# Modulated transformer block with banded softmax attention and gated channel mixing

A Trainium2 kernel in raw Bass, and a series of changes to it. Each change is traced through the code, then its result is given.

The schedule tables fit four batches of 512 rows, so `NB` is 8, `NG` is 2, `NGROUPS` is 8 and `STEPS` is 64; a group is half of one batch's heads, and each step is one block of 64 keys. PE runs score products, transposes and projections into PSUM slots. ACT takes exponentials and splits queries and keys into bf16 parts, DVE does statistics and maxima, Pool splits the maxima and adds the output bias, and `sp` moves most data. Each engine has one program with a fixed order, and every crossing between engines is ordered by a counting semaphore such as `pv_done`, `parts_set`, `biased` or the per-slot `slot_full`. Row maxima of a group are split, turned, copied to `max_rows` and placed by DMA into `q_ops` before the exponential scores that read them are computed.

## The inputs

The reference program's inputs, by name, type and shape:

~~~text
L0_attn_x: float32 [4, 512, 128]
L0_attn_Wq: float32 [128, 128]
L0_attn_bq: float32 [128]
L0_attn_Wk: float32 [128, 128]
L0_attn_bk: float32 [128]
L0_attn_Wv: float32 [128, 128]
L0_attn_bv: float32 [128]
L0_attn_Wo: float32 [128, 128]
L0_attn_bo: float32 [128]
L0_ffn_W_r: float32 [128, 128]
L0_ffn_W_k: float32 [128, 128]
L0_ffn_W_v: float32 [128, 128]
L0_ffn_mu_r: float32 [128]
L0_ffn_mu_k: float32 [128]
L0_c: float32 [4, 128]
L0_wmod: float32 [128, 768]
~~~

## The kernel

This version passes the check below. Parts that the changes do not touch are left out, as marked.

~~~python
import struct
from contextlib import ExitStack
import concourse.bass as bass
from concourse import mybir
F32 = mybir.dt.float32
BF16 = mybir.dt.bfloat16
ACT = mybir.ActivationFunctionType
ALU = mybir.AluOpType
AX = mybir.AxisListType
P = 128
EPS = 1e-5
GATE_FLOOR = 0.25
MASKED = -1e30
ONES = struct.unpack("<f", struct.pack("<I", 0x3F803F80))[0]
def adaln_block(nc, x, Wq, bq, Wk, bk, Wv, bv, Wo, bo, W_r, W_k, W_v, mu_r, mu_k, c, wmod, out):
    B, S, E = x.shape
    D = 8
    NT = S // P
    BLK = 64
    NB = S // BLK
    REACH = P // BLK
    WIN = 2 * REACH + 1
    PAIRS = E // D // 2
    GP = 4
    NG = PAIRS // GP
    NGROUPS = B * NG
    STEPS = NGROUPS * NB
    PARTS = 3
    PRODUCTS = [(0, 0), (0, 1), (0, 2), (1, 0), (1, 1), (2, 0)]
    MAX_ROW = len(PRODUCTS)
    VW = 32
    RING = 4
    LAG = 1
    UNITS = GP * NB // 2
    WARM = 20, 7, 5, 42
    WARM_BETWEEN = 2
    WARM_ROWS = 3
    OPENING = UNITS - 1
    CAUGHT_UP = [[(UNITS - 1, UNITS), (UNITS + 1,)], [(UNITS + 2,), (UNITS + 3,)], [(UNITS + 6,), (UNITS + 7,)]]
    BETWEEN = UNITS + 4, UNITS + 5
    assert E == P and S % P == 0 and NG * GP == PAIRS and GP * VW == P
    STATS, DEVIATION, NORMAL, NORMAL_END, TURN, Q, K, V, Q_END, K_END = range(10)
    PREPARE_AT = {2: [9, 11, 12, 13, 14, 15, 16, 17, 17, 18], 3: [15, 16, 19, 20, 22, 23, 24, 25, 26, 27]}
    (COLUMNS, SPREAD, SIZE, FLOOR, SPREAD_END, SIZE_END, FLOOR_END, BIAS, TURN_WEIGHTS, GATED, FOLD, FOLD_END) = range(12)
    GATES_AT = [2, 3, 4, 5, 6, 7, 8, 9, 9, 15, 28, 29]
    OUT_TURN, OUT, STATS2, DEVIATION2, NORMAL2, NORMAL2_END, TURN2, MIX_GATE, MIX_KEY, GATE, KEY, SQUARE, VALUE, SUM = range(14)
    FINISH_AT = {0: [20, 21, 22, 23, 24, 24, 27, 28, 31, 30, 33, 33, 35, 36],
                 1: [36, 37, 38, 39, 40, 40, 43, 44, 47, 46, 49, 49, 52, 53],
                 2: [51, 53, 55, 55, 56, 56, 57, 58, 58, 60, 61, 61, 63, 64]}
    MOVES_AT = {1: [(1, Q, 1), (2, K, 1), (3, Q_END, 1), (4, K_END, 1)],
                2: [(15, Q, 0), (16, K, 0), (18, Q_END, 0), (19, K_END, 0), (20, Q, 1), (21, K, 1), (22, Q_END, 1), (23, K_END, 1)],
                3: [(24, Q, 0), (25, K, 0), (27, Q_END, 0), (28, K_END, 0), (29, Q, 1), (30, K, 1), (31, Q_END, 1), (32, K_END, 1)]}
    COPIES_AT = {2: 9, 3: 23}
    ROWS_FROM = 3 * P
    HALF = NT // 2
    FINISHES = [(0, 0, NT), (1, 0, NT), (2, 0, NT), (3, 0, HALF), (3, HALF, NT)]
    HURRIED = B - 2
    TAIL = [(3, OUT_TURN), (3, OUT), (4, OUT_TURN), (3, STATS2), (3, DEVIATION2), (4, OUT), (4, STATS2), (4, DEVIATION2),
            (3, NORMAL2), (3, TURN2), (4, NORMAL2), (3, GATE), (4, TURN2), (3, KEY), (3, SQUARE), (4, GATE), (4, KEY),
            (4, SQUARE), (3, VALUE), (3, SUM), (4, VALUE), (4, SUM)]
    WARM_END = {(4, OUT): 14, (3, TURN2): 4}
    TILES_TO = [NT, 2 * NT, 3 * NT, 3 * NT + HALF, 4 * NT]
    ctx = ExitStack()
    with ctx:
        def sb(name, shape, dt=F32):
            return ctx.enter_context(nc.sbuf_tensor(name, shape, dt))
        def sem(name):
            return ctx.enter_context(nc.semaphore(name))
# ... lines 69 to 125 left out
        ps = ctx.enter_context(nc.psum_tensor("ps", [P, 4, 2, 512], F32))
# ... lines 127 to 134 left out
        MIX, SMALL, COPIES = 4 * 16, 5 * 16, 4 * 16
        MOVES = len(PRODUCTS) * 16
        OUTS = len(FINISHES) * 16
        slot_full = [sem(f"slot_full{n}") for n in range(4)]
        PLACE = {}
# ... lines 140 to 161 left out
        def full(*key):
            slot, bank, count = PLACE[key]
            return slot_full[slot], count
        def bank_of(*key):
            slot, bank, count = PLACE[key]
            return ps[:, slot, bank, :]
# ... lines 168 to 172 left out
        def group(n):
            return divmod(n, NG)
        def max_units(s, half):
            if s < len(CAUGHT_UP):
                return list(CAUGHT_UP[s][half])
            return [u for u in (UNITS + 4 + 2 * (s - 1) + half,) if u < NGROUPS * UNITS]
        def split_at(s):
            return [(n, h) for n in range(1, NGROUPS) for h in range(2) if s == NB * (n - 1) + 3 + 4 * h]
        def turned_at(s, half):
            return [(n, h) for n, h in split_at(s - 1) if half == ((n, h) == (NGROUPS - 1, 1))]
        def opening_at(q):
            return {2: [TURN], 5: [V], 11: [Q], 12: [K]}.get(q, [])
        def preparing_at(s):
            return [(1, Q_END)] * (s == 0) + [(1, K_END)] * (s == 1) + [(b, stage) for b, steps in PREPARE_AT.items() for stage, at in enumerate(steps) if s == at]
        def moving_at(s):
            return [(b, stage, g) for b, moves in MOVES_AT.items() for at, stage, g in moves if s == at]
        def gating_at(s):
            return [stage for stage, at in enumerate(GATES_AT) if s == at]
        def finishing_at(s):
            return [(f, stage) for f, steps in FINISH_AT.items() for stage, at in enumerate(steps) if s == at]
        def normalised_at(s):
            found = [(n, 0, NT) for n in range(NGROUPS - 1) if s == NB * (n + 1) + 2]
            return found + [(NGROUPS - 1, 0, HALF)] * (s == STEPS - 1)
        def ended_at(s):
            n, i = divmod(s, NB)
            if n == NGROUPS - 1 and i == NB // 2 - 1 + REACH:
                return [(n, 0, HALF)]
            return [(n, HALF if n == NGROUPS - 1 else 0, NT)] * (i == NB - 1)
        FULL_HIGH = slice(1, WIN, WIN - 2), slice(0, 3, 2)
        LOW_HIGH = slice(0, WIN, WIN - 1), slice(1, 3)
        LOW_FULL = slice(0, WIN - 1, WIN - 2), slice(1, 4, 2)
        LOW, HIGH = (slice(0, 1), slice(1, 2)), (slice(WIN - 1, WIN), slice(2, 3))
# ... lines 205 to 212 left out
        def pe_program():
# ... lines 214 to 222 left out
            def unit(*key):
                slot = units[0] % 3
                units[0] += 1
                return ps[:, slot, :, :], place(key, slot, (0, 1))
            def bank(*key, at=(3, 0), roomy=False):
                slot, n = divmod(spare[0] % 6, 2) if roomy else at
                spare[0] += roomy
                return ps[:, slot, n, :], place(key, slot, (n,))
            def keep_warm(times, to):
                for t in range(times):
                    pe.transpose(to[:, 0:P], identF[:, :], identF[:, :])
            def turn_first(b, at=(3, 0)):
                pe.wait_ge(xn_set, NT * (b + 1))
                to, filled = bank("xnT", b, at=at)
                for t in range(NT):
                    e = pe.transpose(to[:, t * P:(t + 1) * P], first_norm(b)[2][:, t, :], identF[:, :])
                e.then_inc(filled)
            def project(b, k, at=(3, 0)):
                if k == 0:
                    pe.wait_ge(hT_set, b + 1)
# ... lines 243 to 245 left out
                pe.matmul(to, wqk[:, k, :], hT[:, b % 2, :], start=True, stop=True).then_inc(filled)
            def project_v(b, at=(3, 0)):
                if b == 0:
                    pe.wait_ge(v_w_in, 16)
# ... lines 250 to 256 left out
            def prepare(b, stage):
                if stage == TURN:
                    turn_first(b)
                elif stage in (Q, K):
                    project(b, stage - Q, at=(3, 1) if (b, stage) == (1, K) else (3, 0))
                elif stage == V:
                    project_v(b)
# ... lines 264 to 269 left out
            def max_scores(q):
                n, u = divmod(q, UNITS)
                b, g = group(n)
                i2, pp = divmod(u, GP)
                if q == 0:
                    pe.wait_ge(band_set, 6)
                    pe.wait_ge(identB_set, 1)
                if u == 0:
                    pe.wait_ge(q_in[b][g], MOVES)
                    pe.wait_ge(k_in[b][g], MOVES)
                    if b:
                        pe.wait_ge(copied_in[b], COPIES)
                to, filled = unit("max", q)
                if 2 < q < OPENING and not opening_at(q):
                    keep_warm(WARM_BETWEEN, to[:, 0, 3 * P:4 * P])
                for j in range(2):
                    i = 2 * i2 + j
                    for m in range(2):
                        masked_in_place(to, m, j, FULL_HIGH if i == 0 else LOW_FULL if i == NB - 1 else edges(i))
                for j in range(2):
                    i = 2 * i2 + j
                    lo, hi, c0, c1 = window(i)
                    for m in range(2):
                        half_rows = slice(BLK * m, BLK * (m + 1))
                        e = pe.matmul(to[BLK * j:BLK * (j + 1), m, c0:c1],
                                      q_ops[b][half_rows, GP * g + pp, BLK * i:BLK * (i + 1)],
                                      k_ops[b][half_rows, GP * g + pp, BLK * lo:BLK * hi], start=False, stop=True,
                                      skip_group_check=True)
                e.then_inc(filled)
# ... lines 299 to 302 left out
            def exp_scores(s, half):
                n, i = divmod(s, NB)
                b, g = group(n)
                lo, hi, c0, c1 = window(i)
                for blk in range(NB // 2):
                    if half == 0 and i == max(2 * blk - REACH, 0):
                        pe.wait_ge(max_in[n][blk], 16)
                to, filled = unit("exp", s, half)
                for j in range(2):
                    for m in range(2):
                        masked_in_place(to, m, j, edges(i))
                for j in range(2):
                    for m in range(2):
                        half_rows = slice(BLK * m, BLK * (m + 1))
                        e = pe.matmul(to[BLK * j:BLK * (j + 1), m, c0:c1],
                                      k_ops[b][half_rows, GP * g + 2 * half + j, BLK * i:BLK * (i + 1)],
                                      q_ops[b][half_rows, GP * g + 2 * half + j, BLK * lo:BLK * hi], start=False, stop=True,
                                      skip_group_check=True)
                for n, h in turned_at(s, half):
                    e = turn_maxima(n, h, to[:, 0, ROWS_FROM:])
                    PLACE["rows", n, h] = PLACE["exp", s, half]
                e.then_inc(filled)
            def weighted_sums(s):
                n, i = divmod(s, NB)
                b, g = group(n)
                lo, hi, c0, c1 = window(i)
                pe.wait_ge(probs_set, 2 * (s + 1))
                if i == 0:
                    if g == 0:
                        pe.wait_ge(v1_set, b + 1)
                        if b == 0:
                            pe.wait_ge(hi_set, 6)
                    if n:
                        pe.wait_ge(sums_out, n)
                if n == NGROUPS - 1 and i == NB // 2 + REACH:
                    pe.wait_ge(sums_out, NGROUPS)
                for pp in range(GP):
                    e = pe.matmul(ps_sum[VW * pp:VW * (pp + 1), BLK * lo:BLK * hi], vals[b][:, i, GP * g + pp, :],
                                  probs[:, s % RING, pp, c0:c1], start=(i == 0), stop=(i == NB - 1),
                                  skip_group_check=True)
                e.then_inc(pv_done)
            def normalise(n, t0, t1):
                pe.wait_ge(sums_out, n + 1 + (t0 > 0))
                to, filled = bank("sums", n, t0, roomy=t0 > 0)
                for t in range(t0, t1):
                    e = pe.transpose(to[:, t * P:(t + 1) * P], sums_T[:, n % 2, t * P:(t + 1) * P], identF[:, :])
                e.then_inc(filled)
            def gate(stage):
                if stage == COLUMNS:
                    pe.wait_ge(wmod_rest_in, 16)
                    to, filled = bank("mod2")
                    for k, j in enumerate((3, 4)):
                        e = pe.matmul(to[:, k * B:(k + 1) * B], wmod_sb[:, j * E:(j + 1) * E], siluT[:, :], start=True, stop=True)
                    e.then_inc(filled)
                elif stage in (SPREAD, SPREAD_END):
                    k = (stage - SPREAD) // (SPREAD_END - SPREAD)
                    to, filled = bank("gates", k)
                    for t in range(2):
                        b = 2 * k + t
                        e = pe.matmul(to[:, t * 2 * E:(t + 1) * 2 * E], siluT[:, b:b + 1].to_broadcast([P, P]),
                                      wmod_sb[:, :].rearrange("p (k e) -> p k e", k=6)[:, 2::3, :], start=True, stop=True)
                    e.then_inc(filled)
                elif stage == TURN_WEIGHTS:
                    pe.wait_ge(mix_in, MIX)
                    to, filled = bank("mixes")
                    for k in range(3):
                        e = pe.transpose(to[:, k * E:(k + 1) * E], w_in[:, 4 + k, :], identF[:, :])
                    e.then_inc(filled)
            def finish(f, stage):
# ... lines 372 to 393 left out
                elif stage == GATE:
                    pe.wait_ge(h2_set, f + 1)
                    if f == 0:
                        pe.wait_ge(wT_set, 3)
                    if b < B - 1:
                        pe.wait_ge(mixed_set, 2 * f + 1)
# ... lines 400 to 459 left out
            for s in range(STEPS + LAG):
# ... lines 461 to 472 left out
                    exp_scores(s, 1)
                for b, stage in preparing_at(s):
                    prepare(b, stage)
                for stage in gating_at(s):
                    gate(stage)
                for f, stage in finishing_at(s):
                    finish(f, stage)
                for n, t0, t1 in normalised_at(s):
                    normalise(n, t0, t1)
                for q in max_units(s, 1):
                    max_scores(q)
                if s >= LAG:
                    weighted_sums(s - LAG)
            finish(*TAIL[0])
            normalise(NGROUPS - 1, HALF, NT)
            for f, stage in TAIL[1:]:
                finish(f, stage)
                keep_warm(WARM_END.get((f, stage), 0), ps_sum)
        def act_program():
            def modulated(b):
                if b == 0:
                    act.wait_ge(modT_set, 2)
# ... lines 495 to 497 left out
                act.activation(hT[:, b % 2, :], bank_of("xnT", b), ACT.Identity, bias=modT[:, 0, b:b + 1],
                               scale=modT[:, 1, b:b + 1]).then_inc(hT_set)
            def split_first(b, k):
                if k == 0 and b == 0:
                    act.wait_ge(cols_set, 2)
                if k == 0 and b:
                    act.wait_ge(rest_set, 2 * b)
                if k == 0 and b == 1:
                    act.wait_ge(lo_set, 2)
                if k == 0 and b >= 2:
                    for g in range(NG):
                        act.wait_ge(q_in[b - 2][g], MOVES)
                        act.wait_ge(k_in[b - 2][g], MOVES)
                act.wait_ge(*full("qk", b, k))
                bias, made = cols[:, k:k + 1], bank_of("qk", b, k)
                if b:
                    act.activation(qk32[:, k, :], made, ACT.Identity, bias=bias).then_inc(hi_set)
                act.activation(qk_parts_of[b % 2][:, k, 0, :], made, ACT.Identity, bias=bias).then_inc(hi_set)
            def split_second(b, k):
                act.wait_ge(rest_set, 2 * b + k + 1)
                act.copy(qk_parts_of[b % 2][:, k, 1, :], qk_rest[:, k, :]).then_inc(mid_set)
            def values(b):
                act.wait_ge(vals_set, 2 * (b + 1))
                act.wait_ge(*full("v", b))
                act.copy(vals[b][0:BLK, :, :, 0:D],
                         bank_of("v", b)[0:BLK, :].rearrange("p (i h d) -> p i h d", i=NB, d=D)).then_inc(v0_set)
                if b < 2:
                    act.copy(vals[b][BLK:P, :, :, 16:16 + D],
                             bank_of("v", b)[BLK:P, :].rearrange("p (i h d) -> p i h d", i=NB, d=D)).then_inc(v1_set)
            def prepare(b, stage):
                if stage == TURN:
                    modulated(b)
                elif stage in (Q, K):
                    split_first(b, stage - Q)
                elif stage == V:
                    values(b)
                elif stage in (Q_END, K_END):
                    split_second(b, stage - Q_END)
            def move_maxima(n, h):
                if n:
                    for blk in (2 * h, 2 * h + 1):
                        act.wait_ge(max_in[n - 1][blk], 16)
                act.wait_ge(*full("rows", n, h))
                act.copy(max_rows[:, h, :], bank_of("rows", n, h)[0:2 * PARTS * GP * NB // 4, ROWS_FROM:ROWS_FROM + P // 2].bitcast(BF16)).then_inc(rows_out)
            def exp_scores(s, half):
                lo, hi, c0, c1 = window(s % NB)
                if s >= RING and half == 0:
                    act.wait_ge(pv_done, s - RING + 1)
                act.wait_ge(*full("exp", s, half))
                act.activation(probs[:, s % RING, half::2, c0:c1], slot_of("exp", s, half)[:, :, c0:c1], ACT.Exp).then_inc(probs_set)
            def sums(n, t0, t1, s):
                if n >= 2:
                    act.wait_ge(*full("sums", n - 2, 0))
                act.wait_ge(pv_done, s + 1)
                act.copy(sums_T[:, n % 2, P * t0:P * t1], ps_sum[:, P * t0:P * t1]).then_inc(sums_out)
            def gate(stage):
                if stage == TURN_WEIGHTS:
                    act.wait_ge(cols_set, 5)
                    act.wait_ge(*full("mixes"))
                    act.copy(wT[:, 4, :], bank_of("mixes")[:, 2 * E:3 * E]).then_inc(wT_set)
                    for k in range(2):
                        act.copy(wT[:, 5 + k, :], bank_of("mixes")[:, k * E:(k + 1) * E]).then_inc(wT_set)
                elif stage in (FOLD, FOLD_END):
                    k = (stage - FOLD) // (FOLD_END - FOLD)
                    act.wait_ge(wT_set, 3)
                    for before in range(2):
                        act.activation(wT[:, 2 * k + before, :], wT[:, 5 + k, :], ACT.Identity,
                                       scale=cols[:, 3 + k + 2 * before:4 + k + 2 * before]).then_inc(wT_set)
            def finish(f, stage):
                b, t0, t1 = FINISHES[f]
                ts, columns = slice(t0, t1), slice(P * t0, P * t1)
                before = min(f - 1, 2)
                if stage == OUT_TURN:
                    if f:
                        act.wait_ge(*full("wo", before))
                    act.wait_ge(*full("o", f))
                    act.activation(o_T[:, columns], bank_of("o", f)[:, columns], ACT.Identity, bias=cols[:, 2:3],
                                   scale=2.0).then_inc(oT_set)
                elif stage == TURN2:
                    if f == 0:
                        act.wait_ge(h2_zero, 1)
                        act.wait_ge(mod2_set, 2)
                    else:
                        act.wait_ge(mixed_set, 2 * min(f, B - 1))
                    act.wait_ge(*full("xn2T", f))
                    act.activation(h2[:, 1 + P * t0:1 + P * t1], bank_of("xn2T", f)[:, columns], ACT.Identity,
                                   bias=modT[:, 2, b:b + 1], scale=modT[:, 3, b:b + 1]).then_inc(h2_set)
                elif stage == GATE:
                    if f:
                        act.wait_ge(y_set, before + 1)
                    act.wait_ge(*full("r", f))
                    act.activation(gate_r[:, ts, :].rearrange("p t e -> p (t e)"), bank_of("r", f)[:, columns], ACT.Tanh,
                                   scale=0.5).then_inc(r_set)
                elif stage == KEY:
                    if f:
                        act.wait_ge(x2_set, before + 1)
                    act.wait_ge(*full("k2", f))
                    act.activation(k_relu[:, columns], bank_of("k2", f)[:, columns], ACT.Relu).then_inc(relu_set)
                elif stage == SQUARE:
                    if f:
                        act.wait_ge(*full("v2", before))
                    act.wait_ge(relu_set, f + 1)
                    act.square(k_sq[:, columns], k_relu[:, columns]).then_inc(sq_set)
            act.dma_start(c_sb[:, :], c).then_inc(c_in, 16)
            act.wait_ge(half_set, 3)
            act.activation(warm[:, :], minus_half[:, 0:1], ACT.Exp)
            act.wait_ge(c_in, 16)
            act.activation(c_tmp[:, 0, :], c_sb[:, :], ACT.Tanh, scale=0.5).then_inc(c_tanh)
            act.copy(words(q_ops[0][:, :, :]), zero_col.to_broadcast([P, PAIRS * S // 2])).then_inc(q0_cleared)
            act.copy(words(k_ops[0][:, :, :]), ones_col.to_broadcast([P, PAIRS * S // 2])).then_inc(k0_cleared)
            act.wait_ge(small_in, SMALL)
            act.copy(rows_turned[:, :].rearrange("r (a d p) -> r a d p", p=GP, d=D),
                     rows[0:2, :].rearrange("r (a p d) -> r a d p", p=GP, d=D)).then_inc(turned_set)
            modulated(0)
            split_first(0, 0)
            split_first(0, 1)
            split_second(0, 0)
            split_second(0, 1)
            values(0)
            act.copy(vals[1][:, :, :, :].rearrange("p i h w -> p (i h w)"),
                     zero_col.to_broadcast([P, NB * PAIRS * VW])).then_inc(vals1_cleared)
            for q in range(OPENING):
                for stage in opening_at(q):
                    prepare(1, stage)
                if q == UNITS // 2:
                    move_maxima(0, 0)
                    place_maxima(act, 0, 0)
            for s in range(STEPS + LAG + 1):
                if s < STEPS:
                    exp_scores(s, 0)
                if s == 1:
                    move_maxima(0, 1)
                    place_maxima(act, 0, 1)
                for n, h in turned_at(s, 0):
                    move_maxima(n, h)
                for n, t0, t1 in ended_at(s - LAG - 1) if s > LAG else []:
# ... lines 634 to 647 left out
        def dve_program():
            steps = [0]
            def step(instruction):
                instruction.then_inc(dve_steps)
                steps[0] += 1
            def deviation(source, at, u, mv, made):
                for t, tile in zip(at, source):
                    step(dve.bn_stats(stats[:, u, t, :], xt[:, tile, :]))
                dve.wait_ge(dve_steps, steps[0])
                for t in at:
                    dve.bn_aggr(mv[:, t, :], stats[:, u, t, :]).then_inc(made)
            def first_deviation(b, t0, t1):
# ... lines 660 to 665 left out
                deviation(range(NT * b + t0, NT * b + t1), range(t0, t1), 0, mv, var_set)
            def normal(tiles, at, mv, rs, to, made):
                for t, tile in zip(at, tiles):
                    dve.tensor_scalar(to[:, t, :], xt[:, tile, :], mv[:, t, 0:1], rs[:, t:t + 1],
                                      ALU.subtract, ALU.mult).then_inc(made)
            def first_normal(b):
                dve.wait_ge(rstd_set, b + 1)
                mv, rs, to = first_norm(b)
                normal(range(NT * b, NT * (b + 1)), range(NT), mv, rs, to, xn_set)
            def rest_of(k):
                dve.wait_ge(hi_set, k + 1)
                dve.scalar_tensor_tensor(qk_rest[:, k, :], bank_of("qk", 0, k), cols[:, k:k + 1],
                                         qk_parts_of[0][:, k, 0, :], ALU.add, ALU.subtract).then_inc(rest_set)
            def low_of(k):
                dve.wait_ge(mid_set, k + 1)
# ... lines 681 to 686 left out
            def prepare(b, stage):
                if stage in (STATS, DEVIATION):
                    first_deviation(b, HALF * (stage - STATS), HALF * (stage - STATS + 1))
# ... lines 690 to 705 left out
            def normalise(n, t0, t1):
                b, g = group(n)
                ts, nt = slice(t0, t1), t1 - t0
                if n and g == 0:
                    dve.wait_ge(*full("o", b - 1))
                dve.wait_ge(*full("sums", n, t0))
                turned = bank_of("sums", n, t0)[:, P * t0:P * t1].rearrange("p (t h w) -> p t h w", t=nt, w=16)
                step(dve.reciprocal(inv[:, n % 2, ts, :], turned[:, :, :, D]))
                dve.wait_ge(dve_steps, steps[0])
                dst = o_tok[:, ts, :].rearrange("p t (g h d) -> p t g h d", g=NG, d=D)[:, :, g, :, :]
                dve.tensor_tensor(dst, turned[:, :, :, 0:D],
                                  inv[:, n % 2, ts, :].unsqueeze(3).to_broadcast([P, nt, 2 * GP, D]), ALU.mult).then_inc(o_set)
            def gate(stage):
                if stage == COLUMNS:
                    dve.wait_ge(*full("mod2"))
                    made = bank_of("mod2")[:, 0:2 * B].rearrange("p (k b) -> p k b", k=2)
                    dve.tensor_copy(modT[:, 2:3, :], made[:, 0:1, :]).then_inc(mod2_set)
                    dve.tensor_scalar(modT[:, 3:4, :], made[:, 1:2, :], 1.0, None, ALU.add).then_inc(mod2_set)
                elif stage in (SPREAD, SPREAD_END):
                    k = (stage - SPREAD) // (SPREAD_END - SPREAD)
                    dve.wait_ge(*full("gates", k))
                    dve.tensor_scalar(g_sign[:, k, :], bank_of("gates", k), 0.0, 0.5, ALU.is_ge, ALU.subtract).then_inc(g_set)
                elif stage in (SIZE, SIZE_END):
                    k = (stage - SIZE) // (SIZE_END - SIZE)
                    dve.wait_ge(g_set, 2 * k + 1)
                    dve.scalar_tensor_tensor(g_size[:, k, :], g_sign[:, k, :], 2.0, bank_of("gates", k), ALU.mult, ALU.mult).then_inc(g_set)
                elif stage in (FLOOR, FLOOR_END):
                    k = (stage - FLOOR) // (FLOOR_END - FLOOR)
                    dve.wait_ge(g_set, 2 * k + 2)
                    dve.scalar_tensor_tensor(g_size[:, k, :], g_size[:, k, :], GATE_FLOOR, g_sign[:, k, :], ALU.max, ALU.mult).then_inc(gates_set)
# ... lines 736 to 835 left out
        def pool_program():
# ... lines 837 to 844 left out
            def normal(u, b, t0, t1, made):
                for t in range(t0, t1):
                    pool.tensor_scalar(xn[:, u, t, :], xt[:, NT * b + t, :], mean_var[:, u, t, 0:1], rstd[:, u, t:t + 1],
                                       ALU.subtract, ALU.mult).then_inc(made)
# ... lines 849 to 860 left out
            def prepare(b, stage):
                if stage == DEVIATION:
                    first_inverse(b)
                elif stage == NORMAL:
                    pool.wait_ge(rstd_set, b + 1)
                    pool.wait_ge(*full("xnT", 0 if b == 2 else b - 1))
                    normal(0, b, 0, HALF, xn_set)
                elif stage == NORMAL_END:
                    normal(0, b, HALF, NT, xn_set)
                elif stage in (Q, K):
                    rest_of(b, stage - Q)
                elif stage in (Q_END, K_END):
                    low_of(b, stage - Q_END)
            def split_maxima(n, h):
                nm, rest = neg_max[:, n % 2, h, :, :, :], max_rest[:, h, :, :, :]
                parts = [max_parts[:, h, :, :, part, :] for part in range(PARTS)]
                if n:
                    pool.wait_ge(*full("rows", n - 1, h))
                pool.wait_ge(neg_max_set, UNITS * n + UNITS // 2 * (h + 1))
                step(pool.tensor_copy(parts[0], nm))
                pool.wait_ge(pool_steps, steps[0])
                step(pool.tensor_tensor(rest, nm, parts[0], ALU.subtract))
                pool.wait_ge(pool_steps, steps[0])
                step(pool.tensor_copy(parts[1], rest))
                pool.wait_ge(pool_steps, steps[0])
                pool.tensor_tensor(parts[2], rest, parts[1], ALU.subtract).then_inc(parts_set)
            def clear_vals(b):
                if b == 1:
                    pool.wait_ge(vals1_cleared, 1)
                else:
                    pool.memset(vals[b][:, :, :, :], 0.0).then_inc(vals_cleared)
                    pool.wait_ge(vals_cleared, b + 1 - (b > 0))
                for m in range(2):
                    if m:
                        pool.wait_ge(vals_set, 2 * b + 1)
                    pool.memset(vals[b][BLK * m:BLK * (m + 1), :, :, 16 * m + D:16 * m + D + 1], 1.0).then_inc(vals_set)
                pool.wait_ge(vals_set, 2 * b + 2)
            def gate(stage):
                if stage == BIAS:
                    pool.wait_ge(bo_in, 16)
                    pool.wait_ge(gates_set, 2)
                    pool.tensor_scalar(bo_rows[:, :], bo_rows[:, :], 2.0, None, ALU.mult).then_inc(gates_set)
                    pool.wait_ge(gates_set, 3)
                    pool.tensor_tensor(bo_gated[:, :, :], gates[:, :, 0, :], bo_rows[:, :].unsqueeze(1).to_broadcast([P, B, E]),
                                       ALU.mult).then_inc(bo_set)
                elif stage == GATED:
                    pool.wait_ge(wT_set, 1)
                    pool.wait_ge(mix_in, MIX)
                    pool.tensor_tensor(wo_gated[:, :, :], gates[:, :, 0, :], w_in[:, 3, :].unsqueeze(1).to_broadcast([P, B, E]),
                                       ALU.mult).then_inc(gated_set)
                    pool.tensor_tensor(wv_gated[:, :, :], gates[:, :, 1, :], wT[:, 4, :].unsqueeze(1).to_broadcast([P, B, E]),
                                       ALU.mult).then_inc(gated_set)
            def add_bias(b):
                xb = xt[:, NT * b:NT * (b + 1), :]
                pool.wait_ge(xn_set, NT * (b + 1))
                pool.wait_ge(bo_set, 1)
                pool.tensor_tensor(xb, xb, bo_gated[:, b, :].unsqueeze(1).to_broadcast([P, NT, E]), ALU.add).then_inc(biased)
            def mix(f, k):
                if f:
                    pool.wait_ge(*full(("r", "k2")[k], f - 1))
                else:
                    pool.wait_ge(*full("xnT", 1))
                pool.wait_ge(diff_set, f + 1)
                pool.wait_ge(cols_set, 5)
                if f or k:
                    pool.wait_ge(mixed_set, 2 * f + k)
                pool.tensor_scalar(h2_part, h2_diff[:, :], cols[:, 5 + k:6 + k], None, ALU.mult).then_inc(part_set)
                pool.wait_ge(part_set, 2 * f + k + 1)
                pool.tensor_tensor(mixed[:, k, :], h2_part, h2[:, 1:1 + S], ALU.add).then_inc(mixed_set)
            def finish(f, stage):
                b, t0, t1 = FINISHES[f]
                hurried, before = b >= HURRIED, min(f - 1, 2)
                xb = xt[:, NT * b:NT * (b + 1), :]
                if stage == OUT_TURN and b < B - 1:
                    add_bias(b)
                elif stage == DEVIATION2:
                    if f:
                        pool.wait_ge(xn2_set, TILES_TO[before])
                    pool.wait_ge(var2_set, TILES_TO[f])
                    inverse_deviation(rstd[:, 1, t0:t1], mean_var[:, 1, t0:t1, 1], rstd2_set)
                elif stage == NORMAL2 and not hurried:
                    pool.wait_ge(rstd2_set, f + 1)
                    if f:
                        pool.wait_ge(*full("xn2T", f - 1))
                    normal(1, b, 0, HALF, xn2_set)
                elif stage == NORMAL2_END and not hurried:
                    normal(1, b, HALF, NT, xn2_set)
                elif stage == MIX_GATE and not hurried:
                    if f:
                        pool.wait_ge(*full("v2", f - 1))
                    pool.wait_ge(h2_set, f + 1)
                    pool.tensor_tensor(h2_diff[:, :], h2[:, 0:S], h2[:, 1:1 + S], ALU.subtract).then_inc(diff_set)
                    mix(f, 0)
                elif stage == MIX_KEY and not hurried:
                    mix(f, 1)
                elif stage == SUM and not hurried:
                    pool.wait_ge(y_set, f + 1)
                    pool.tensor_tensor(xb, xb, y2[:, :, :], ALU.add).then_inc(x2_set)
            pool.memset(identF[:, :], 0.0).then_inc(zeroed)
            pool.memset(minus_half[:, :], -0.5).then_inc(half_set)
            pool.memset(fills[:, 0:1], 0.0).then_inc(half_set)
            pool.memset(fills[:, 1:2], ONES).then_inc(half_set)
            pool.memset(band[:, :, :], 0.0).then_inc(zeroed)
            pool.wait_ge(zeroed, 2)
# ... lines 965 to 977 left out
                                   base=0, pattern=[[-1, BLK]], channel_multiplier=1).then_inc(band_set)
            pool.wait_ge(band_set, 6)
            first_inverse(1)
            keys(pool, 0, 0, 0, hi_set, 2)
            keys(pool, 0, 0, 1, mid_set, 2)
            keys(pool, 0, 0, 2, lo_set, 2)
            for b in range(1, B):
                clear_vals(b)
            for q in range(OPENING):
                if opening_at(q) == [K]:
                    split_maxima(0, 1)
                for stage in opening_at(q):
                    prepare(1, stage)
                if q == UNITS // 2:
                    split_maxima(0, 0)
            for s in range(STEPS + LAG):
                for n, h in split_at(s):
                    split_maxima(n, h)
                for f, stage in finishing_at(s):
                    finish(f, stage)
                for stage in gating_at(s):
                    gate(stage)
                for b, stage in preparing_at(s):
                    prepare(b, stage)
                if s == STEPS - NB:
                    add_bias(B - 1)
            for f, stage in TAIL:
                finish(f, stage)
        def place_maxima(queue, n, h):
            b, g = group(n)
            count, blocks = 2 * PARTS * GP, NB // 4
            first = BLK - PARTS * D + MAX_ROW
            queue.wait_ge(rows_out, 2 * n + h + 1)
            for i in range(blocks):
                at = P * (blocks * h + i)
                queue.dma_start(q_ops[b][first:first + D * (2 * PARTS - 1) + 1:D, GP * g:GP * (g + 1), at:at + P],
                                max_rows[count * i:count * (i + 1), h, :]).then_inc(max_in[n][blocks * h + i], 16)
        def moved(queue, to, b, g, r, k, part, arrived):
            queue.dma_start(to[r:P:D, GP * g:GP * (g + 1), :],
                            qk_parts_of[b % 2][BLK * g:BLK * (g + 1), k, part, :]).then_inc(arrived, 16)
        def queries(queue, b, g, part, ready, count):
            if part == 0 and b == 0:
                queue.wait_ge(q0_cleared, 1)
            queue.wait_ge(ready, count)
            for r, product in enumerate(PRODUCTS):
                if product[0] == part:
                    moved(queue, q_ops[b], b, g, r, 0, part, q_in[b][g])
        def keys(queue, b, g, part, ready, count):
            if part == 0 and b == 0:
                queue.wait_ge(k0_cleared, 1)
            queue.wait_ge(ready, count)
            for r, product in enumerate(PRODUCTS):
                if product[1] == part:
                    moved(queue, k_ops[b], b, g, r, 1, part, k_in[b][g])
        def sp_program():
            def load_x(b):
                sp.dma_start(xt[:, NT * b:NT * (b + 1), :], x[b].rearrange("(t p) e -> p t e", p=P)).then_inc(x_in[b], 16)
            def move(b, stage, g):
                if stage == Q:
                    queries(sp, b, g, 0, hi_set, 4 * b)
                elif stage == K:
                    keys(sp, b, g, 0, hi_set, 4 * b + 2)
                elif stage == Q_END:
                    queries(sp, b, g, 1, mid_set, 2 * b + 1)
                    queries(sp, b, g, 2, lo_set, 2 * b + 1)
                elif stage == K_END:
                    keys(sp, b, g, 1, mid_set, 2 * b + 2)
                    keys(sp, b, g, 2, lo_set, 2 * b + 2)
            def copy_constants(b):
                for ops in (q_ops, k_ops):
                    for r in range(MAX_ROW, D):
                        sp.dma_start(ops[b][r:P:D, :, :], ops[0][D - 1:P:D, :, :]).then_inc(copied_in[b], 16)
            def store(f):
                b, t0, t1 = FINISHES[f]
                sp.wait_ge(x2_set, f + 1)
                sp.dma_start(out[b].rearrange("(t p) e -> p t e", p=P)[:, t0:t1, :],
                             xt[:, NT * b + t0:NT * b + t1, :]).then_inc(out_done, 16)
            load_x(0)
            sp.dma_start(wmod_sb[:, 0:2 * E], wmod[:, 0:2 * E]).then_inc(wmod_in, 16)
            for n, w in enumerate((Wq, Wk)):
                sp.dma_start(w_in[:, n, :], w).then_inc(qk_w_in, 16)
            for n, v in enumerate((bq, bk, bv, mu_r, mu_k)):
                sp.dma_start(rows[n:n + 1, :], v.rearrange("(a d) -> a d", a=1)).then_inc(small_in, 16)
            load_x(1)
            sp.dma_start(w_in[:, 2, :], Wv).then_inc(v_w_in, 16)
            for g in range(1):
                for part, ready in enumerate((hi_set, mid_set, lo_set)):
                    queries(sp, 0, g, part, ready, 1)
            for part, ready in enumerate((hi_set, mid_set, lo_set)):
                queries(sp, 0, 1, part, ready, 1)
                keys(sp, 0, 1, part, ready, 2)
            sp.dma_start(wmod_sb[:, 2 * E:6 * E], wmod[:, 2 * E:6 * E]).then_inc(wmod_rest_in, 16)
            sp.dma_start(bo_rows[:, :], bo.rearrange("(a d) -> a d", a=1).to_broadcast([P, E])).then_inc(bo_in, 16)
            for n, w in enumerate((Wo, W_r, W_k, W_v)):
                sp.dma_start(w_in[:, 3 + n, :], w).then_inc(mix_in, 16)
            copy_constants(1)
            for b in range(2, B):
                load_x(b)
            for stage in (Q, K, Q_END, K_END):
                move(1, stage, 0)
            for s in range(STEPS + LAG):
                for n, h in split_at(s - 1):
                    place_maxima(sp, n, h)
                for b, stage, g in moving_at(s):
                    move(b, stage, g)
# ... lines 1083 to 1088 left out
            for f in range(B - 1, len(FINISHES)):
                store(f)
            sp.wait_ge(out_done, OUTS)
        pe_program()
        act_program()
# ... lines 1094 to 1096 left out
_INS = ['L0_attn_x', 'L0_attn_Wq', 'L0_attn_bq', 'L0_attn_Wk', 'L0_attn_bk', 'L0_attn_Wv', 'L0_attn_bv',
        'L0_attn_Wo', 'L0_attn_bo', 'L0_ffn_W_r', 'L0_ffn_W_k', 'L0_ffn_W_v', 'L0_ffn_mu_r', 'L0_ffn_mu_k',
        'L0_c', 'L0_wmod']
def kernel(**inputs):
# ... lines 1101 to 1106 left out
    for name in _INS:
        a = _np.ascontiguousarray(inputs[name])
        arrays[f"in_{name}_dram"] = a
        args.append(nc.dram_tensor(f"in_{name}_dram", a.shape, _mybir.dt.from_np(a.dtype), kind="ExternalInput").ap())
    shape = inputs['L0_attn_x'].shape
    args.append(nc.dram_tensor("out_0_dram", shape, _mybir.dt.float32, kind="ExternalOutput").ap())
# ... lines 1113 to 1116 left out
~~~

## The check

Each version is built for the chip and then run in the instruction-level simulator with its race detector on. The run must end, and the outputs must be finite and agree with the reference within bounds. A version can fail by a data race (a PSUM bank conflict among them), a semaphore race, a deadlock, NaN or inf, wrong values, a read of memory that it has not written, or a refusal by the build. The simulator fills memory that was never written with NaN and refuses most reads of bytes that still belong to an earlier tile.

## Change 1, to the kernel above

~~~diff
--- before.py
+++ after.py
@@ -34,7 +34,7 @@
     UNITS = GP * NB // 2
     WARM = 20, 7, 5, 42
     WARM_BETWEEN = 2
-    WARM_ROWS = 3
+    WARM_ROWS = 6
     OPENING = UNITS - 1
     CAUGHT_UP = [[(UNITS - 1, UNITS), (UNITS + 1,)], [(UNITS + 2,), (UNITS + 3,)], [(UNITS + 6,), (UNITS + 7,)]]
     BETWEEN = UNITS + 4, UNITS + 5
@@ -46,11 +46,11 @@
     OUT_TURN, OUT, STATS2, DEVIATION2, NORMAL2, NORMAL2_END, TURN2, MIX_GATE, MIX_KEY, GATE, KEY, SQUARE, VALUE, SUM = range(14)
     FINISH_AT = {0: [20, 21, 22, 23, 24, 24, 27, 28, 31, 30, 33, 33, 35, 36],
                  1: [36, 37, 38, 39, 40, 40, 43, 44, 47, 46, 49, 49, 52, 53],
-                 2: [51, 53, 55, 55, 56, 56, 57, 58, 58, 60, 61, 61, 63, 64]}
+                 2: [51, 53, 55, 55, 56, 56, 58, 59, 59, 61, 62, 62, 63, 64]}
     MOVES_AT = {1: [(1, Q, 1), (2, K, 1), (3, Q_END, 1), (4, K_END, 1)],
                 2: [(15, Q, 0), (16, K, 0), (18, Q_END, 0), (19, K_END, 0), (20, Q, 1), (21, K, 1), (22, Q_END, 1), (23, K_END, 1)],
                 3: [(24, Q, 0), (25, K, 0), (27, Q_END, 0), (28, K_END, 0), (29, Q, 1), (30, K, 1), (31, Q_END, 1), (32, K_END, 1)]}
-    COPIES_AT = {2: 9, 3: 23}
+    COPIES_AT = {2: 6, 3: 10}
     ROWS_FROM = 3 * P
     HALF = NT // 2
     FINISHES = [(0, 0, NT), (1, 0, NT), (2, 0, NT), (3, 0, HALF), (3, HALF, NT)]
@@ -181,15 +181,19 @@
         def turned_at(s, half):
             return [(n, h) for n, h in split_at(s - 1) if half == ((n, h) == (NGROUPS - 1, 1))]
         def opening_at(q):
-            return {2: [TURN], 5: [V], 11: [Q], 12: [K]}.get(q, [])
+            return {2: [TURN], 5: [V], 12: [Q]}.get(q, [])
         def preparing_at(s):
-            return [(1, Q_END)] * (s == 0) + [(1, K_END)] * (s == 1) + [(b, stage) for b, steps in PREPARE_AT.items() for stage, at in enumerate(steps) if s == at]
+            return [(1, stage) for at, stage in enumerate((K, Q_END, K_END)) if s == at] + [(b, stage) for b, steps in PREPARE_AT.items() for stage, at in enumerate(steps) if s == at]
         def moving_at(s):
             return [(b, stage, g) for b, moves in MOVES_AT.items() for at, stage, g in moves if s == at]
         def gating_at(s):
             return [stage for stage, at in enumerate(GATES_AT) if s == at]
         def finishing_at(s):
             return [(f, stage) for f, steps in FINISH_AT.items() for stage, at in enumerate(steps) if s == at]
+        def passing_at(s):
+            return bool({stage for b, stage in preparing_at(s)} & {TURN, Q, K, V} or normalised_at(s)
+                        or set(gating_at(s)) & {COLUMNS, SPREAD, SPREAD_END, TURN_WEIGHTS}
+                        or {stage for f, stage in finishing_at(s)} & {OUT_TURN, OUT, TURN2, GATE, KEY, VALUE})
         def normalised_at(s):
             found = [(n, 0, NT) for n in range(NGROUPS - 1) if s == NB * (n + 1) + 2]
             return found + [(NGROUPS - 1, 0, HALF)] * (s == STEPS - 1)
@@ -280,7 +284,7 @@
                     if b:
                         pe.wait_ge(copied_in[b], COPIES)
                 to, filled = unit("max", q)
-                if 2 < q < OPENING and not opening_at(q):
+                if 2 < q < UNITS + 6 and not opening_at(q):
                     keep_warm(WARM_BETWEEN, to[:, 0, 3 * P:4 * P])
                 for j in range(2):
                     i = 2 * i2 + j
@@ -322,10 +326,13 @@
                     e = turn_maxima(n, h, to[:, 0, ROWS_FROM:])
                     PLACE["rows", n, h] = PLACE["exp", s, half]
                 e.then_inc(filled)
-            def weighted_sums(s):
+            def weighted_sums(s, piece=0, pieces=1):
                 n, i = divmod(s, NB)
                 b, g = group(n)
                 lo, hi, c0, c1 = window(i)
+                middle = (lo + hi + 1) // 2
+                lo, hi = (lo if piece == 0 else middle), (hi if piece == pieces - 1 else middle)
+                c0, c1 = BLK * (lo - i + REACH), BLK * (hi - i + REACH)
                 pe.wait_ge(probs_set, 2 * (s + 1))
                 if i == 0:
                     if g == 0:
@@ -340,7 +347,8 @@
                     e = pe.matmul(ps_sum[VW * pp:VW * (pp + 1), BLK * lo:BLK * hi], vals[b][:, i, GP * g + pp, :],
                                   probs[:, s % RING, pp, c0:c1], start=(i == 0), stop=(i == NB - 1),
                                   skip_group_check=True)
-                e.then_inc(pv_done)
+                if piece == pieces - 1:
+                    e.then_inc(pv_done)
             def normalise(n, t0, t1):
                 pe.wait_ge(sums_out, n + 1 + (t0 > 0))
                 to, filled = bank("sums", n, t0, roomy=t0 > 0)
@@ -479,10 +487,13 @@
                     finish(f, stage)
                 for n, t0, t1 in normalised_at(s):
                     normalise(n, t0, t1)
+                pieces = 2 if max_units(s, 1) and (s - LAG) % NB and s >= LAG and not passing_at(s) else 1
+                if pieces == 2:
+                    weighted_sums(s - LAG, 0, pieces)
                 for q in max_units(s, 1):
                     max_scores(q)
                 if s >= LAG:
-                    weighted_sums(s - LAG)
+                    weighted_sums(s - LAG, pieces - 1, pieces)
             finish(*TAIL[0])
             normalise(NGROUPS - 1, HALF, NT)
             for f, stage in TAIL[1:]:
@@ -621,7 +632,6 @@
                     prepare(1, stage)
                 if q == UNITS // 2:
                     move_maxima(0, 0)
-                    place_maxima(act, 0, 0)
             for s in range(STEPS + LAG + 1):
                 if s < STEPS:
                     exp_scores(s, 0)
@@ -984,13 +994,13 @@
             for b in range(1, B):
                 clear_vals(b)
             for q in range(OPENING):
-                if opening_at(q) == [K]:
-                    split_maxima(0, 1)
                 for stage in opening_at(q):
                     prepare(1, stage)
                 if q == UNITS // 2:
                     split_maxima(0, 0)
             for s in range(STEPS + LAG):
+                if s == 0:
+                    split_maxima(0, 1)
                 for n, h in split_at(s):
                     split_maxima(n, h)
                 for f, stage in finishing_at(s):
@@ -999,7 +1009,7 @@
                     gate(stage)
                 for b, stage in preparing_at(s):
                     prepare(b, stage)
-                if s == STEPS - NB:
+                if s == STEPS - NB - 4:
                     add_bias(B - 1)
             for f, stage in TAIL:
                 finish(f, stage)
@@ -1070,6 +1080,7 @@
             sp.dma_start(bo_rows[:, :], bo.rearrange("(a d) -> a d", a=1).to_broadcast([P, E])).then_inc(bo_in, 16)
             for n, w in enumerate((Wo, W_r, W_k, W_v)):
                 sp.dma_start(w_in[:, 3 + n, :], w).then_inc(mix_in, 16)
+            place_maxima(sp, 0, 0)
             copy_constants(1)
             for b in range(2, B):
                 load_x(b)
~~~

The change splits some `weighted_sums` calls around `max_scores`, moves `place_maxima` for group 0's first half to `sp`, and shifts batch 1's K stages, warm-up, constant copies and `add_bias`. Two things are to be checked: whether the two pieces accumulate every column of `ps_sum` exactly once before `pv_done`, and whether nothing that leads to the `rows_out` count awaited by `sp` depends on `sp`'s later transfers.

With `pieces` at 2, piece 0 takes blocks `lo` to `middle` and piece 1 takes `middle` to `hi`; `c0, c1 = BLK * (lo - i + REACH), BLK * (hi - i + REACH)` moves the `probs` columns with them. The test `(s - LAG) % NB` excludes `i == 0`, so neither piece has `start` set and no written-bits are cleared between them. Only the last piece increments `pv_done`, and the Trainium skill's page "TensorE: Matmul & The Clock Gate" has matmuls complete in program order. Each column is added once, and `pv_done` still rises by one per step.

`place_maxima(sp, 0, 0)` waits for `rows_out` at 1, from ACT's `move_maxima(0, 0)` at `q` 8. Its parts need `neg_max_set` at 8, so units 0 to 7, which need `q_in[0][0]` and `k_in[0][0]`. `sp` issues the queries above this line and Pool issues the keys; `load_x(1)` and `Wv` are above it too. Below it come `copy_constants(1)`, awaited only `if b`, from unit 32, then later batches and batch 1's moves. No circle forms, and `max_in[0][0]` and `max_in[0][1]` reach 16. `add_bias(B - 1)` at step 52 still follows batch 2's at 51, and the first `weighted_sums` waits for `hi_set` at 6, behind ACT's split of batch 1's K.

Verdict: it passes the check.

Result: the version passed the check.

## Change 2, on top of change 1

~~~diff
--- before.py
+++ after.py
@@ -1009,7 +1009,7 @@
                     gate(stage)
                 for b, stage in preparing_at(s):
                     prepare(b, stage)
-                if s == STEPS - NB - 4:
+                if s == STEPS - 2 * NB + 2:
                     add_bias(B - 1)
             for f, stage in TAIL:
                 finish(f, stage)
~~~

The change moves the pool engine's `add_bias(B - 1)` from step `STEPS - NB - 4` to step `STEPS - 2 * NB + 2`. Two things are to be checked: whether each count of `biased` still stands for the batch whose `xt` rows its waiter goes on to use, and whether `xn_set` at `NT * B` covers every earlier reader of the last batch's `xt`.

`add_bias(b)` ends in one anonymous increment of `biased`, so a waiter can name a count but no batch. Pool reaches `add_bias(b)` for batches 0, 1 and 2 through `if stage == OUT_TURN and b < B - 1:`, at the first entries of `FINISH_AT`: steps 20, 36 and 51. The moved test fires at `STEPS - 2 * NB + 2`, which is 64 - 16 + 2 = 50.

At step 50 `biased` stands at 2. Batch 3's add takes it to 3, and batch 2's add at step 51 takes it to 4. The third count, which stood for batch 2, now arrives while `xt[:, 8:12, :]` is still to be rewritten. The stage of finish 2 that needs the third count can pass its wait and read those rows before or during Pool's write to them. Nothing in the count orders the two, which is a data race on `xt`.

The second place holds. `pool.wait_ge(xn_set, NT * (b + 1))` asks for 16, reached by `NORMAL_END` of batch 3 at step 20, and those normalisations follow that batch's statistics through `rstd_set`.

Verdict: it fails with a data race.

Result: the version failed with a data race.

~~~text
RaceCondition: Single-core race (core 0)
READ(xt) without proper synchronization with prior op WRITE(xt) which is Pool instruction #153, but this READ is only synchronized with Pool instructions through #152.
Prior Instruction I-4761 :  PL TensorTensor wait:S[bo_set]>=1 out=[dt.float32@xt_set+1024:[[2048, 128], [1, 512]]] in=[dt.float32@xt_set+1024:[[2048, 128], [1, 512]], dt.float32@bo_gated_set+256:[[512, 128], [0, 4], [1, 128]]] op=AluOpType.add  update:S[biased]++1
Current Instruction I-4351 : DVE TensorTensor wait:S[slot_full3]>=39 out=[dt.float32@xt_set+1024:[[2048, 128], [1, 512]]] in=[dt.float32@ps_set+3072:[[4096, 128], [1, 512]], dt.float32@xt_set+1024:[[2048, 128], [1, 512]]] op=AluOpType.add  update:S[x1_set]++1
~~~

## Change 3, to the kernel above

~~~diff
--- before.py
+++ after.py
@@ -991,6 +991,8 @@
                 if q == UNITS // 2:
                     split_maxima(0, 0)
             for s in range(STEPS + LAG):
+                if s == 0:
+                    split_maxima(0, 1)
                 for n, h in split_at(s):
                     split_maxima(n, h)
                 for f, stage in finishing_at(s):
@@ -999,7 +1001,7 @@
                     gate(stage)
                 for b, stage in preparing_at(s):
                     prepare(b, stage)
-                if s == STEPS - NB:
+                if s == STEPS - NB - 4:
                     add_bias(B - 1)
             for f, stage in TAIL:
                 finish(f, stage)
@@ -1029,6 +1031,10 @@
             for r, product in enumerate(PRODUCTS):
                 if product[1] == part:
                     moved(queue, k_ops[b], b, g, r, 1, part, k_in[b][g])
+        def copy_constants(queue, b):
+            for ops in (q_ops, k_ops):
+                for r in range(MAX_ROW, D):
+                    queue.dma_start(ops[b][r:P:D, :, :], ops[0][D - 1:P:D, :, :]).then_inc(copied_in[b], 16)
         def sp_program():
             def load_x(b):
                 sp.dma_start(xt[:, NT * b:NT * (b + 1), :], x[b].rearrange("(t p) e -> p t e", p=P)).then_inc(x_in[b], 16)
~~~

The change adds a `split_maxima(0, 1)` call at the pool's step 0, runs `add_bias(B - 1)` four steps earlier, and defines an outer `copy_constants` taking a queue. Two things are to be checked: whether `split_maxima(0, 1)` runs once, so that `max_parts` and `parts_set` match what their readers expect, and whether the `biased` counts still arrive in batch order.

The opening loop still has `if opening_at(q) == [K]:`, which is true at `q` 12, so `split_maxima(0, 1)` runs there and takes `parts_set` from 1 to 2. The added lines call it again at the head of step 0. The second call finds `neg_max_set` already at 16, and `if n:` skips the wait on `full("rows", n - 1, h)` because `n` is 0. Nothing holds it back.

At `parts_set` 2 PE may turn group 0's second half, reading `max_parts[:, 1]`. Pool's second run rewrites those bytes with no order against that read: the count PE waited for belongs to the first run. That is a data race on `max_parts`. The rewritten bytes are equal, so this overlap alone would not change a value on a chip. The third increment is worse, since `parts_set` stands at 3 before group 1's first half is split at step 3.

The other parts are quiet. `add_bias(B - 1)` at step 52 follows batch 2's at 51, so `biased` keeps batch order. The outer `copy_constants` is hidden inside `sp_program` by its own definition.

Verdict: it fails with a data race.

Result: the version failed with a data race.

~~~text
RaceCondition: Single-core race (core 0)
READ(max_parts) without proper synchronization with prior op WRITE(max_parts) which is Pool instruction #49, but this READ is only synchronized with Pool instructions through #47.
Prior Instruction I-4415 :  PL TensorCopy wait:S[neg_max_set]>=16 out=[dt.bfloat16@max_parts_set+48:[[96, 128], [12, 4], [1, 4]]] in=[dt.float32@neg_max_set+16:[[64, 128], [1, 16]]]  update:S[pool_steps]++1
Current Instruction I-410 :  PE Matmult wait:S[parts_set]>=2 out=[dt.bfloat16@ps_set+6912:[[8192, 48], [1, 128]]] in=[dt.bfloat16@identB_set:[[128, 128], [1, 128]], dt.bfloat16@max_parts_set+48:[[96, 128], [1, 48]]] start_tensor_calc=True stop_tensor_calc=True is_transpose=True tile_size=(128, 64) tile_position=(0, 0)  update:S[slot_full3]++1
  Fi
~~~

## Change 4, to the kernel above

~~~diff
--- before.py
+++ after.py
@@ -554,15 +554,13 @@
                 if stage == TURN_WEIGHTS:
                     act.wait_ge(cols_set, 5)
                     act.wait_ge(*full("mixes"))
+                    for k in range(2):
+                        for before in range(2):
+                            act.activation(wT[:, 2 * k + before, :], bank_of("mixes")[:, k * E:(k + 1) * E], ACT.Identity,
+                                           scale=cols[:, 3 + k + 2 * before:4 + k + 2 * before]).then_inc(wT_set)
                     act.copy(wT[:, 4, :], bank_of("mixes")[:, 2 * E:3 * E]).then_inc(wT_set)
                     for k in range(2):
                         act.copy(wT[:, 5 + k, :], bank_of("mixes")[:, k * E:(k + 1) * E]).then_inc(wT_set)
-                elif stage in (FOLD, FOLD_END):
-                    k = (stage - FOLD) // (FOLD_END - FOLD)
-                    act.wait_ge(wT_set, 3)
-                    for before in range(2):
-                        act.activation(wT[:, 2 * k + before, :], wT[:, 5 + k, :], ACT.Identity,
-                                       scale=cols[:, 3 + k + 2 * before:4 + k + 2 * before]).then_inc(wT_set)
             def finish(f, stage):
                 b, t0, t1 = FINISHES[f]
                 ts, columns = slice(t0, t1), slice(P * t0, P * t1)
@@ -609,6 +607,8 @@
             act.copy(rows_turned[:, :].rearrange("r (a d p) -> r a d p", p=GP, d=D),
                      rows[0:2, :].rearrange("r (a p d) -> r a d p", p=GP, d=D)).then_inc(turned_set)
             modulated(0)
+            act.copy(vals[1][:, :, :, :].rearrange("p i h w -> p (i h w)"),
+                     zero_col.to_broadcast([P, NB * PAIRS * VW])).then_inc(vals1_cleared)
             split_first(0, 0)
             split_first(0, 1)
             split_second(0, 0)
~~~

The change makes the folded weights in `TURN_WEIGHTS` directly from the `mixes` bank, ahead of the plain copies, and adds a clear of `vals[1]` before `split_first(0, 0)`. Two things are to be checked: whether every wait on `wT_set` still covers the `wT` slices read behind it, and whether every clear of `vals[1]` finishes before `clear_vals(1)` writes its ones.

In `TURN_WEIGHTS` the four folded slices now take `wT_set` to 4, `wT[:, 4, :]` is the fifth increment, and `wT[:, 5, :]` and `wT[:, 6, :]` are the sixth and seventh. Pool's `GATED` stage still has `pool.wait_ge(wT_set, 1)` before it reads `wT[:, 4, :]`. Count 1 now means only `wT[:, 0, :]`, so this wait by itself no longer covers its slice. `GATED` is at step 15, though, and the second place is met before step 0.

ACT now clears `vals[1]` twice: once after `modulated(0)` and again, on the line that was there before, after `values(0)`. Each clear increments `vals1_cleared`, to 1 and then to 2. Pool's `clear_vals(1)` runs `pool.wait_ge(vals1_cleared, 1)`, which the first clear satisfies, and then writes ones at columns 8 and 24 of each 32-wide entry.

ACT's second clear still covers all of `vals[1]`, and nothing orders it before those ones. Two unordered writes meet on the same bytes; a late clear wipes the columns that sum the softmax denominators. The version has a data race on `vals[1]`.

Verdict: it fails with a data race.

Result: the version failed with a data race.

~~~text
RaceCondition: Single-core race (core 0)
WRITE(vals1) without proper synchronization with prior op WRITE(vals1) which is Activation instruction #15, but this WRITE is only synchronized with Activation instructions through #12.
Prior Instruction I-3260 : ACT TensorCopy out=[dt.float32@vals1_set:[[2048, 128], [1, 2048]]] in=[dt.float32@fills_set:[[2, 128], [0, 2048]]]  update:S[vals1_cleared]++1
Current Instruction I-4377 :  PL Memset wait:S[vals1_cleared]>=1 out=[dt.float32@vals1_set+8:[[2048, 64], [32, 64]]] mode=Const constant=1065353216  update:S[vals_set]++1
~~~

## Change 5, on top of change 1

~~~diff
--- before.py
+++ after.py
@@ -34,7 +34,7 @@
     UNITS = GP * NB // 2
     WARM = 20, 7, 5, 42
     WARM_BETWEEN = 2
-    WARM_ROWS = 6
+    WARM_ROWS = 3
     OPENING = UNITS - 1
     CAUGHT_UP = [[(UNITS - 1, UNITS), (UNITS + 1,)], [(UNITS + 2,), (UNITS + 3,)], [(UNITS + 6,), (UNITS + 7,)]]
     BETWEEN = UNITS + 4, UNITS + 5
@@ -1009,7 +1009,7 @@
                     gate(stage)
                 for b, stage in preparing_at(s):
                     prepare(b, stage)
-                if s == STEPS - NB - 4:
+                if s == STEPS - 2 * NB + 2:
                     add_bias(B - 1)
             for f, stage in TAIL:
                 finish(f, stage)
~~~

The change sets `WARM_ROWS` back from 6 to 3 and moves `add_bias(B - 1)` to step `STEPS - 2 * NB + 2`. Two things are to be checked: whether the work counted by `WARM_ROWS` leaves no result that any engine reads, and whether the order of `add_bias` calls keeps each `biased` count tied to the batch its waiter reads from `xt`.

`keep_warm` transposes `identF` into the bank it is handed and has no `then_inc`, so the number of such transposes enters no semaphore count. `WARM_ROWS`, whose use is in lines left out, is by its name one of these warm-up counts; three in place of six shortens filler on PE and moves no wait. The first place closes there.

Pool's bias additions to `xt` are told apart only by how often `biased` has risen. `finishing_at` yields `OUT_TURN` for finishes 0, 1 and 2 at steps 20, 36 and 51, giving batches 0, 1 and 2. The test `if s == STEPS - 2 * NB + 2:` is true at step 50, one step before the last of these.

Pool therefore adds in the order 0, 1, 3, 2. After step 50 `biased` is 3 with batch 3 done and batch 2 untouched. The stage of finish 2 that needs the third count is released by the wrong batch. It can read batch 2's tiles 8 to 11 of `xt` while Pool's `pool.tensor_tensor(xb, xb, ...)` for them is still to come, with no semaphore between the two. That is a data race on `xt`.

Verdict: it fails with a data race.

Result: the version failed with a data race.

~~~text
RaceCondition: Single-core race (core 0)
READ(xt) without proper synchronization with prior op WRITE(xt) which is Pool instruction #153, but this READ is only synchronized with Pool instructions through #152.
Prior Instruction I-4758 :  PL TensorTensor wait:S[bo_set]>=1 out=[dt.float32@xt_set+1024:[[2048, 128], [1, 512]]] in=[dt.float32@xt_set+1024:[[2048, 128], [1, 512]], dt.float32@bo_gated_set+256:[[512, 128], [0, 4], [1, 128]]] op=AluOpType.add  update:S[biased]++1
Current Instruction I-4348 : DVE TensorTensor wait:S[slot_full3]>=39 out=[dt.float32@xt_set+1024:[[2048, 128], [1, 512]]] in=[dt.float32@ps_set+3072:[[4096, 128], [1, 512]], dt.float32@xt_set+1024:[[2048, 128], [1, 512]]] op=AluOpType.add  update:S[x1_set]++1
~~~

## Change 6, on top of change 1

~~~diff
--- before.py
+++ after.py
@@ -493,7 +493,7 @@
                 for q in max_units(s, 1):
                     max_scores(q)
                 if s >= LAG:
-                    weighted_sums(s - LAG, pieces - 1, pieces)
+                    weighted_sums(s - LAG)
             finish(*TAIL[0])
             normalise(NGROUPS - 1, HALF, NT)
             for f, stage in TAIL[1:]:
@@ -632,6 +632,7 @@
                     prepare(1, stage)
                 if q == UNITS // 2:
                     move_maxima(0, 0)
+                    place_maxima(act, 0, 0)
             for s in range(STEPS + LAG + 1):
                 if s < STEPS:
                     exp_scores(s, 0)
~~~

The change makes the closing `weighted_sums` call use its default arguments after any first-piece call, and adds `place_maxima(act, 0, 0)` to the opening. Two things are to be checked: whether every product of `vals` and `probs` enters `ps_sum` exactly once, and whether the 16 awaited on `max_in[0][0]` and `max_in[0][1]` means that all writes of those maxima into `q_ops[0]` have landed.

When `pieces` is 2, the first call adds blocks `lo` to `middle`, and the closing call, now with `piece=0, pieces=1`, adds `lo` to `hi`. Neither has `start` set, so the first blocks enter `ps_sum` twice. Step 4 is the first such step. This is a wrong sum that only the comparison of outputs would show; the second place fails earlier, around the opening.

The version it starts from has `place_maxima(sp, 0, 0)`, and the diff adds the same placement on ACT's queue. Both wait only for `rows_out` at 1, and both write the same six rows of `q_ops[0]`. They sit on different queues, and neither waits for the other's `max_in[0][0]`, so two writes to the same bytes are unordered: a data race.

The shared count also loses its meaning. By the Trainium skill's page "DMA: Bandwidth & Descriptors", 6 destination rows and 24 source rows give 6 engines, and the issuing sequencer posts the other 10 increments at once. Two transfers post 20 without waiting for any data, so PE's wait for 16 can pass before either has landed.

Verdict: it fails with a data race.

Result: the version failed with a data race.

~~~text
RaceCondition: Single-core race (core 0)
WRITE(q_ops0) without proper synchronization with prior op WRITE(q_ops0) that updates max_in0_0 to 16, but this WRITE only waited on max_in0_0 >= 0. Both are SDMA packets (numbered per (queue, engine) ring, over the whole run, in the order their producers registered them): prior is packets on HWDGE queue of SP (qSPDynamicHW) engines 0,1,2,3,4,5 (#35 on engine 0); current is packets on HWDGE queue of Activation (qActDynamicHW) engines 0,1,2,3,4,5 (#1 on engine 0): different DMA queues, and nothing but a waited semaphore orders packets across queues. Remedy: wait the earlier DMA's semaphore befo [cut]
[cut]
~~~
